# A change to a kernel

A Trainium2 kernel in raw Bass. Each change is traced through the code before it is run; then its result is given, and at the end why.

## The inputs

From the reference program:

~~~python
kernel_name = 'mk_adaln_d1_jaxref_r8_7d505d'
~~~

The reference program's inputs, by name, type and shape:

~~~text
L0_attn_X: float32 [16, 512, 128]
L0_attn_W_in: float32 [772, 128]
L0_attn_conv_w: float32 [512, 4]
L0_attn_conv_b: float32 [512]
L0_attn_dt_bias: float32 [4]
L0_attn_A_log: float32 [4]
L0_attn_D: float32 [4]
L0_attn_norm_w: float32 [256]
L0_attn_W_out: float32 [128, 256]
L0_ffn_Wg: float32 [8, 128]
L0_ffn_W1: float32 [8, 256, 128]
L0_ffn_b1: float32 [8, 256]
L0_ffn_W2: float32 [8, 256, 128]
L0_ffn_b2: float32 [8, 256]
L0_ffn_W3: float32 [8, 128, 256]
L0_ffn_b3: float32 [8, 128]
L0_c: float32 [16, 128]
L0_wmod: float32 [128, 768]
~~~

## The kernel

This version passes the check below. Parts that the changes do not touch are left out, as marked.

~~~python
import math
from contextlib import ExitStack
import concourse.bass as bass
from concourse import mybir
ALU = mybir.AluOpType
ACT = mybir.ActivationFunctionType
AX = mybir.AxisListType
F32 = mybir.dt.float32
F32R = mybir.dt.float32r
U32 = mybir.dt.uint32
I32 = mybir.dt.int32
P = 128
B = 16
L = 512
C = L // P
D = 128
# ... lines 17 to 21 left out
E = 8
FT = 2
EPS = 1e-5
SA, CA, GA, SB, CB, GB = range(6)
NP = B // 2
J = 2 * C
CS = C * 2 * NH
TR = 256
NTOK = B * L
PT = 2 * 2 * L // TR
LAG = E - 1
NTILES = NP * PT + LAG
REGION = NTOK
# ... lines 35 to 42 stand in the diff
W3R, W3T = 3, 4
W3B = FT * D + 2 * FT + D
PAY = 2 * D + 2
TABLE = (("ident", P), ("upto", P), ("after", P), ("before", P), ("expo", J), ("experts", E), ("conv_w", NCT * KC),
         ("conv_b", NCT), ("norm_w", 2), ("dt_bias", CS), ("a_log", CS), ("d_row", DI), ("ct", B), ("wg", E),
# ... lines 48 to 54 stand in the diff
        def sb(name, shape, dt=F32):
            return ctx.enter_context(nc.sbuf_tensor(name, shape, dt))
        def bank(name, n=1):
            return ctx.enter_context(nc.psum_tensor(name, [P, 512] if n == 1 else [P, n, 512], F32))
        def sem(name):
            return ctx.enter_context(nc.semaphore(name))
        table = sb("table", [P, NTABLE])
# ... lines 62 to 77 left out
        ident, upto, after, before = part["ident"], part["upto"], part["after"], part["before"]
# ... lines 79 to 81 left out
        x = sb("x", [P, XR, J, D])
        touch = sb("touch", [P, 4])
        stats = sb("stats", [P, J, 6])
        mv1, mv2 = sb("mv1", [P, J, 2]), sb("mv2", [P, J, 2])
        var1, var2 = sb("var1", [P, J]), sb("var2", [P, J])
        rstd1, rstd2 = sb("rstd1", [P, J]), sb("rstd2", [P, J])
        shift1, shift2 = sb("shift1", [P, J]), sb("shift2", [P, J])
# ... lines 89 to 127 left out
        h2 = h
        payload = sb("payload", [P, J, PAY])
# ... lines 130 to 136 left out
        wtop = sb("wtop", [P, 2, J])
# ... lines 138 to 153 left out
        begun = sb("begun", [P, 2 * PT - 1, E + 1])
        mine = sb("mine", [P, 2 * PT - 1, E])
        tile_part = sb("tile_part", [P, 2 * PT - 1, E])
        tile_sum = sb("tile_sum", [P, 2 * PT - 1])
# ... lines 158 to 190 left out
        x_in = [sem(f"x_in{k}") for k in range(XR)]
        gate_a_in, gate_b_in = (sem("gate_a_in0"), sem("gate_a_in1")), (sem("gate_b_in0"), sem("gate_b_in1"))
        vec_step = sem("vector_step")
        norm1_var, norm1_rstd, norm1_shift = sem("norm1_var"), sem("norm1_rstd"), sem("norm1_shift")
        xn_ready, xt_all, h_ready, split_h = sem("xn_ready"), sem("xn_turned"), sem("h_ready"), sem("h_split")
        dt_psum, dt_taken, neg_abs_ready, exp_neg_ready, da_ready = (sem("dt_psum"), sem("dt_taken"), sem("neg_abs_ready"),
# ... lines 197 to 209 left out
        norm2_var, norm2_rstd, norm2_shift = sem("norm2_var"), sem("norm2_rstd"), sem("norm2_shift")
        xn2_ready, h2_psum, h2_ready = sem("xn2_ready"), sem("h2_psum"), sem("h2_ready")
        h2tok_psum, h2tok_ready = sem("h2tok_psum"), sem("h2tok_ready")
        logit_psum, logit_taken, gap_ready, tanh_ready = (sem("logit_psum"), sem("logit_taken"), sem("gap_ready"),
                                                          sem("tanh_ready"))
        hots_ready, pos_psum, pos_taken, pos_ready = sem("hots_ready"), sem("pos_psum"), sem("pos_taken"), sem("pos_ready")
        scattered, pads_ready, pads_sent = sem("scattered"), sem("pads_ready"), sem("pads_sent")
        payload_ready, second_ready, seq_ready = sem("payload_ready"), sem("second_weight_ready"), sem("seq_ready")
# ... lines 218 to 225 left out
        o_psum, o_taken, ro_ready, added = sem("o_psum"), sem("o_taken"), sem("ro_ready"), sem("added")
        x1_stored, pad_set = sem("x1_stored"), sem("pad_set")
        def wait(eng, s, v):
            if v > 0:
                eng.wait_ge(s, v)
        def wide(ap, n):
            return ap.unsqueeze(2).to_broadcast([P, ap.shape[1], n])
# ... lines 233 to 239 stand in the diff
            return 0 <= t < NTILES
        def whl_at(t):
            if t < T0:
                return whl[:, t % WR, :], whl_in[t % WR], 16 * (t // WR + 1), t - WR
            k = (t - T0) % WT
            tile = (h_hi[:, :], h_lo[:, :], whl[:, T0 % WR, :], whl[:, (T0 + 1) % WR, :])[k]
            return tile, whl_tail_in[k], 16 * ((t - T0) // WT + 1), (t - WT if t - WT >= T0 else T0 + k - 2 - WR if k >= 2 else -1)
        def w3b_at(t):
            if t < T0:
                return w3b[:, t % W3R, :], w3b_in[t % W3R], 16 * (t // W3R + 1), t - W3R
            k = (t - T0) % W3T
            return (w3b_tail[k // 2][:, (k % 2) * W3B:(k % 2 + 1) * W3B], w3b_tail_in[k], 16 * ((t - T0) // W3T + 1),
                    t - W3T if t - W3T >= T0 else -1)
        def xs_at(t):
            if t < T0:
                return xs[:, t % XSR, :, :], xs_in[t % XSR], 16 * (t // XSR + 1), t - XSR
            k = (t - T0) % XST
            return (xs_tail[:, k * 2 * PAY:(k + 1) * 2 * PAY].rearrange("p (c m) -> p c m", c=2), xs_tail_in[k],
                    16 * ((t - T0) // XST + 1), t - XST if t - XST >= T0 else -1)
        def turned(t):
            return FX[:, 0:TR] if t <= T0 else T[:, t % 2, 0:TR]
        block = ctx.enter_context(nc.Block())
        @block.sync
        def _(sp_):
            xv = d["x"].rearrange("b (c p) m -> p b c m", p=P)
            ov = d["out"][0:NTOK, :].rearrange("(b c p) m -> p b c m", p=P, c=C)
            def load_x(p):
                if p >= XR:
                    sp_.wait_ge(x1_stored, 16 * (p - XR + 1))
                    sp_.wait_ge(xn2_ready, p - XR + 1)
                sp_.dma_start(x[:, p % XR, :, :].rearrange("p (k c) m -> p k c m", k=2),
                              xv[:, 2 * p:2 * p + 2, :, :]).then_inc(x_in[p % XR], 16)
            def store_x1(p):
                sp_.wait_ge(x1_ready, p + 1)
                sp_.dma_start(ov[:, 2 * p:2 * p + 2, :, :],
                              x[:, p % XR, :, :].rearrange("p (k c) m -> p k c m", k=2)).then_inc(x1_stored, 16)
# ... lines 276 to 283 left out
            def load_tile(t):
# ... lines 285 to 287 left out
                if t == T0:
                    sp_.wait_ge(z_psum, 4 * NP)
                    sp_.wait_ge(in_psum, NCT * NP)
                    sp_.wait_ge(mixed, C * NP)
                    sp_.wait_ge(xdecay_ready, (C - 1) * NP)
                    sp_.wait_ge(ya_psum, C * NP)
                    sp_.wait_ge(tok_psum, C * NP)
                p = (t + LAG) // PT
                if p < NP:
                    sp_.wait_ge(seq_ready, p + 1)
                else:
                    sp_.wait_ge(seq_ready, NP + 1)
# ... lines 300 to 307 left out
                if p < NP:
                    sp_.wait_ge(scattered, 16 * 2 * J * (p + 1))
# ... lines 310 to 313 left out
                sp_.dma_start(tile, d["rows"][bass.ds(r, TR), :].rearrange("(c p) m -> p c m", p=P)).then_inc(came, 16)
# ... lines 315 to 321 left out
            load_x(0)
            for dst, src in ((table[:, :], "table"), (wmod, "wmod"), (wout, "wout")):
                sp_.dma_start(dst, d[src]).then_inc(consts_in, 16)
            load_x(1)
# ... lines 326 to 335 left out
            load_gate_b(0)
            load_x(2)
            sp_.wait_ge(zero_ready, 1)
            sp_.wait_ge(pad_set, 1)
            sp_.dma_start(d["out"][NTOK:NTOK + TR, :].rearrange("(c p) m -> p c m", p=P),
                          zero[:, :].unsqueeze(1).to_broadcast([P, 2, D])).then_inc(dump_set, 16)
            sp_.dma_start(d["rows"][DUMP:DUMP + TR, :].rearrange("(c p) m -> p c m", p=P), pad[:, :, :]).then_inc(dump_set, 16)
# ... lines 343 to 352 stand in the diff
            for t in range(T0 + 2, NTILES):
                load_tile(t)
            sp_.wait_ge(x1_stored, 16 * NP)
            sp_.wait_ge(dump_set, 32)
            sp_.wait_ge(added, 32 * NTILES)
        @block.gpsimd
        def _(pool):
# ... lines 360 to 367 left out
            def power(dst, src, ready, n, done):
                wait(pool, ready, n)
                nc.gpsimd.tensor_tensor(out=dst[:, :], in0=src[:, :], in1=expo[:, :], op=ALU.pow).then_inc(done, 1)
            def weight_by_dt(p, c):
                wait(pool, tok_ready, C * p + c + 1)
                wait(pool, da_ready, p + 1)
                wait(pool, ya_psum, C * p + c - 1)
                nc.gpsimd.tensor_tensor(out=xdt[:, c % 2, :, :].rearrange("p k (h d) -> p k h d", h=NH),
                                        in0=tok[:, c, :, 0:DI].rearrange("p k (h d) -> p k h d", h=NH),
                                        in1=dt[:, c * J:(c + 1) * J].rearrange("p (k h) -> p k h", k=2).unsqueeze(3).to_broadcast([P, 2, NH, HD]),
                                        op=ALU.mult).then_inc(xdt_ready, 1)
            def weight_by_d(p, c):
                wait(pool, y_ready, C * p + c - 1)
                nc.gpsimd.tensor_tensor(out=xskip[:, c % 2, :, :], in0=tok[:, c, :, 0:DI],
                                        in1=d_row.unsqueeze(1).to_broadcast([P, 2, DI]), op=ALU.mult).then_inc(xskip_ready, 1)
            def weight_by_decay(p, c):
# ... lines 384 to 403 left out
                                        op=ALU.mult).then_inc(wo_ready, 1)
            def scatter(p, n):
                k, j = divmod(n, J)
                if n == 0:
                    pool.wait_ge(payload_ready, p + 1)
                    pool.wait_ge(pos_ready, p + 1)
                if n == J:
# ... lines 411 to 416 stand in the diff
                    pool.wait_ge(dump_set, 32)
                pool.indirect_dma_start(d["rows"], bass.IndirectOffsetOnAxis(ap=pad_pos[:, n // 2, n % 2:n % 2 + 1], axis=0),
                                        pad[:, n % 2, :], None).then_inc(pads_sent, 16)
            def add_out(t):
                pool.wait_ge(ro_ready, t + 1)
                pool.wait_ge(added, 32 * t) if t > 0 else pool.wait_ge(dump_set, 32)
                pool.wait_ge(x1_stored, 16 * min((t + LAG) // PT + 1, NP))
                tile, came, n, _ = xs_at(t)
                pool.wait_ge(came, n)
                for c in range(2):
                    pool.indirect_dma_start(d["out"], bass.IndirectOffsetOnAxis(ap=tile[:, c, PAY - 1:PAY].bitcast(U32), axis=0),
# ... lines 428 to 476 stand in the diff
            nc.scalar.activation(exp_a[:, :], a_log, ACT.Exp).then_inc(s_act, 1)
            nc.scalar.activation(cs[:, :], ct[:, :], ACT.Silu).then_inc(s_cs, 1)
            act.wait_ge(s_mod, 1)
            for r in (SA, SB):
                nc.scalar.activation(mod[:, r, :], FG[:, r * B:(r + 1) * B], ACT.Copy)
            for r in (CA, CB):
                last = nc.scalar.activation(mod[:, r, :], FG[:, r * B:(r + 1) * B], ACT.Copy, bias=1.0)
# ... lines 484 to 489 left out
            def normalise(src, rstd, shift, ready, n, done):
                wait(act, ready, n)
                for j in range(J):
                    last = nc.scalar.activation(xn[:, j, :], src[:, j, :], ACT.Identity, bias=shift[:, j:j + 1],
                                                scale=rstd[:, j:j + 1])
                last.then_inc(done, 1)
            def modulate(dst, r_shift, r_scale, p, psum, done):
                act.wait_ge(psum, p + 1)
                for k in range(2):
                    b = 2 * p + k
                    last = nc.scalar.activation(dst[:, k * L:(k + 1) * L], T[:, k, :], ACT.Identity,
                                                bias=mod[:, r_shift, b:b + 1], scale=mod[:, r_scale, b:b + 1])
                last.then_inc(done, 1)
            def take_tokens(p, c):
                act.wait_ge(tok_psum, C * p + c + 1)
                nc.scalar.activation(tok[:, c, :, :], T[:, :, 0:DI + P], ACT.Copy).then_inc(tok_ready, 1)
            def squares(p, c):
                act.wait_ge(y_ready, C * p + c + 1)
                for k in range(2):
                    last = nc.scalar.activation(square[:, c, k, :], y[:, c % 2, k, :], ACT.Square,
                                                accum_out=ss[:, k * C + c:k * C + c + 1])
                last.then_inc(sq_ready, 1)
            def take_yt(p, c):
                act.wait_ge(yt_psum, C * p + c + 1)
                nc.scalar.activation(yt[:, c, :, :].rearrange("p k e -> p (k e)"), S[:, :], ACT.Copy).then_inc(yt_ready, 1)
            def conv_first(f, t):
                act.wait_ge(in_psum, NCT * f + t + 1)
                nc.scalar.activation(xbc[:, t, :, :], T[:, :, :], ACT.Identity, bias=conv_b[:, t:t + 1],
                                     scale=conv_w[:, t * KC + KC - 1:t * KC + KC]).then_inc(tap0, 1)
            def conv_silu(f, t):
                act.wait_ge(tapped, NCT * f + t + 1)
                nc.scalar.activation(xbc[:, t, :, :], xbc[:, t, :, :], ACT.Silu).then_inc(silued, 1)
            def z_silu(f, m):
# ... lines 523 to 529 left out
            def exponentials(f):
# ... lines 531 to 553 left out
            def load_payload(p):
                act.wait_ge(h2tok_psum, p + 1)
                wait(act, scattered, 16 * 2 * J * p)
                nc.scalar.activation(payload[:, :, 0:D], T[:, :, :].rearrange("p k (c m) -> p (k c) m", c=C),
                                     ACT.Copy).then_inc(h2tok_ready, 1)
                act.wait_ge(gate_b_in[p % 2], 16 * (p // 2 + 1))
                for k in range(2):
                    last = nc.scalar.activation(payload[:, k * C:(k + 1) * C, D:2 * D],
# ... lines 562 to 642 stand in the diff
                if is_tile(t + 2):
                    expert_input(t + 2)
        @block.vector
        def _(vec):
            count = [0]
            def link(ins):
                count[0] += 1
                ins.then_inc(vec_step, 1)
                vec.wait_ge(vec_step, count[0])
# ... lines 652 to 676 left out
            def stats_of(src, k):
                for j in range(k * C, (k + 1) * C):
                    last = nc.vector.bn_stats(stats[:, j, :], src[:, j, :])
                return last
            def variance(mv, var, done):
                nc.vector.tensor_copy(touch[:, 0:1], stats[:, 0, 0:1])
                for j in range(J):
                    last = nc.vector.bn_aggr(mv[:, j, :], stats[:, j, :])
                link(last)
                nc.vector.tensor_scalar(var[:, :], mv[:, :, 1], EPS, None, ALU.add).then_inc(done, 1)
            def shift_of(mv, rstd, shift, ready, n, done):
                vec.wait_ge(ready, n)
                nc.vector.scalar_tensor_tensor(out=shift[:, :], in0=mv[:, :, 0], scalar=-1.0, in1=rstd[:, :],
                                               op0=ALU.mult, op1=ALU.mult).then_inc(done, 1)
            def split_input(f):
                vec.wait_ge(h_ready, f + 1)
                link(nc.vector.tensor_copy(h_hi[:, :], h[:, :]))
                nc.vector.tensor_tensor(out=h_lo[:, :], in0=h[:, :], in1=h_hi[:, :].bitcast(F32),
                                        op=ALU.subtract).then_inc(split_h, 1)
            def softplus_exponent(f):
                vec.wait_ge(dt_psum, f + 1)
                nc.vector.tensor_tensor(out=raw[:, :], in0=S[:, 0:CS], in1=dt_bias, op=ALU.add).then_inc(dt_taken, 1)
                vec.wait_ge(dt_taken, f + 1)
                nc.vector.scalar_tensor_tensor(out=neg_abs[:, :], in0=raw[:, :], scalar=-1.0, in1=raw[:, :],
                                               op0=ALU.mult, op1=ALU.min).then_inc(neg_abs_ready, 1)
# ... lines 702 to 719 left out
            def conv_taps(f, t):
# ... lines 721 to 733 left out
            def mix_chunk(p, c):
                wait(vec, decayed, J * (p + 1))
                wait(vec, gm_ready, p + 1)
                wait(vec, ya_psum, C * p + c - 1)
                nc.vector.tensor_tensor(out=mix[:, c % 2, :, :, :], in0=decay[:, c, :, :, :],
                                        in1=gm[:, :, c, :].unsqueeze(2).to_broadcast([P, 2, NH, P]),
                                        op=ALU.mult).then_inc(mixed, 1)
# ... lines 741 to 755 left out
            def y_chunk(p, c):
# ... lines 757 to 781 left out
            def mean_square(p):
                vec.wait_ge(sq_ready, C * (p + 1))
                nc.vector.tensor_scalar(ms[:, :], ss[:, :], 1.0 / DI, EPS, ALU.mult, ALU.add).then_inc(ms_ready, 1)
            def residual(p):
                vec.wait_ge(rstdy_ready, p + 1)
                vec.wait_ge(out_psum, p + 1)
                for j in range(J):
                    last = nc.vector.scalar_tensor_tensor(out=x[:, p % XR, j, :], in0=T[:, j // C, (j % C) * D:(j % C + 1) * D],
                                                          scalar=rstdy[:, j:j + 1], in1=x[:, p % XR, j, :],
# ... lines 791 to 799 stand in the diff
                    last = nc.vector.max(top[:, j, :], logit[:, j, :])
                link(last)
                nc.vector.tensor_tensor(out=gap[:, :], in0=top[:, :, 0], in1=top[:, :, 1], op=ALU.subtract).then_inc(gap_ready, 1)
                for j in range(J):
                    last = nc.vector.max_index(topi[:, j, :], top[:, j, :], logit[:, j, :])
                link(last)
                link(nc.vector.tensor_copy(topf[:, :, :], topi[:, :, 0:2].rearrange("p j k -> p k j")))
# ... lines 807 to 844 left out
            def rows(p):
# ... lines 846 to 856 left out
                wait(vec, scattered, 16 * 2 * J * p)
                vec.wait_ge(tanh_ready, p + 1)
                nc.vector.tensor_scalar(wtop[:, 1, :], tanh[:, :], -0.5, 0.5, ALU.mult, ALU.add)
                nc.vector.tensor_scalar(payload[:, :, 2 * D], tanh[:, :], 0.5, 0.5, ALU.mult, ALU.add)
                nc.vector.tensor_scalar(payload[:, :, 2 * D + 1].bitcast(U32), part["token"], float(p * 2 * L), None, ALU.add)
                nc.vector.tensor_copy(pos[:, :, :], posf[:, :, :]).then_inc(pos_ready, 1)
            def new_tiles(p):
# ... lines 864 to 866 left out
                first = max(PT * p - LAG, 0)
                n = PT * (p + 1) - first
# ... lines 869 to 871 left out
            def last_tiles():
# ... lines 873 to 876 left out
                first = NP * PT - LAG
# ... lines 878 to 884 left out
                link(nc.vector.tensor_scalar(pad_end[:, :], tiles_of[:, :], float(TR), None, ALU.mult))
                link(nc.vector.tensor_tensor(out=pad_in[:, :, :], in0=pad_row[:, :, :], in1=wide(pad_end[:, :], 2), op=ALU.is_lt))
                link(nc.vector.tensor_tensor(out=pad_row[:, :, :], in0=pad_row[:, :, :], in1=wide(part["region"], 2), op=ALU.add))
                link(nc.vector.tensor_scalar(seq_part[:, 0:2, :].rearrange("p a b -> p (a b)"), part["pad_dump"],
                                             float(DUMP - NTOK), None, ALU.add))
                dump = seq_part[:, 0:2, :].rearrange("p a b -> p (a b)").rearrange("p (e k) -> p e k", e=E)
                link(nc.vector.tensor_tensor(out=pad_row[:, :, :], in0=pad_row[:, :, :], in1=dump, op=ALU.subtract))
# ... lines 892 to 900 stand in the diff
                                        op=ALU.subtract).then_inc(xl_ready, 1)
            def expert_hidden(t):
                vec.wait_ge(sg_ready, t + 1)
                vec.wait_ge(uv_psum, t + 1)
                wait(vec, o_psum, t - 1)
                w = w3b_at(t)[0]
# ... lines 907 to 911 left out
            def expert_out(t):
# ... lines 913 to 915 left out
                                        in1=w[:, FT * D + 2 * FT:].unsqueeze(1).to_broadcast([P, 2, D]),
                                        op=ALU.add).then_inc(o_taken, 1)
                vec.wait_ge(o_taken, t + 1)
                wait(vec, added, 32 * (t - 1))
                for c in range(2):
                    last = nc.vector.scalar_tensor_tensor(out=ro[:, t % 2, c, :], in0=osum[:, c, :], scalar=rows_in[:, c, 2 * D:2 * D + 1],
# ... lines 922 to 928 stand in the diff
                    if is_tile(t):
                        expert_hidden(t)
                    if is_tile(t + 1):
                        expert_low(t + 1)
                if K is not None:
                    if s == 0:
                        masked_g(K)
# ... lines 936 to 982 stand in the diff
                        stats_of(x[:, H % XR, :, :], 0)
                        link(stats_of(x[:, H % XR, :, :], 1))
                        variance(mv1, var1, norm1_var)
                        if H == 0:
                            split_win()
                            set_pads()
# ... lines 989 to 1006 stand in the diff
        @block.tensor
        def _(pe):
            back = {}
            def take(name):
                if name in back:
                    pe.wait_ge(*back[name])
# ... lines 1013 to 1017 left out
            for r in (SA, CA, SB, CB):
# ... lines 1019 to 1026 left out
            def turn_norm1(f):
                pe.wait_ge(xn_ready, f + 1)
                take("T")
                for j in range(J):
                    last = nc.tensor.transpose(T[:, j // C, (j % C) * P:(j % C + 1) * P], xn[:, j, :], ident)
                last.then_inc(xt_all, 1)
                back["T"] = (h_ready, f + 1)
            def time_steps(f):
                pe.wait_ge(h_ready, f + 1)
# ... lines 1036 to 1041 left out
                last.then_inc(dt_psum, 1)
                back["S"] = (dt_taken, f + 1)
            def project_in(f, t):
                if t == 0:
                    pe.wait_ge(split_h, f + 1)
# ... lines 1047 to 1055 left out
            def project_z(f, m):
# ... lines 1057 to 1070 left out
            def segments(f, m):
                name = ("YA", "YB")[m % 2]
                pe.wait_ge(mda_ready, C * f + m // 2 + 1)
                take(name)
                nc.tensor.matmul((YA, YB)[m % 2][:, :], after, mda[:, m // 2, (m % 2) * NH:(m % 2 + 1) * NH, :].rearrange("p h t -> p (h t)"),
                                 start=True, stop=True).then_inc(seg_psum, 1)
                back[name] = (decayed, J * f + m + 1)
# ... lines 1078 to 1086 left out
            def to_tokens(p, c):
                take("T")
                for k in range(2):
                    for n in range(3):
                        last = nc.tensor.transpose(T[:, k, n * P:(n + 1) * P], xbc[:, n, k, c * P:(c + 1) * P], ident)
                last.then_inc(tok_psum, 1)
                back["T"] = (tok_ready, C * p + c + 1)
            def intra(p, c):
# ... lines 1095 to 1104 left out
            def inter(p, c):
# ... lines 1106 to 1112 left out
            def new_state(p, c):
# ... lines 1114 to 1120 left out
            def turn_y(p, c):
# ... lines 1122 to 1140 left out
            def turn_norm2(p):
                take("T")
                pe.wait_ge(xn2_ready, p + 1)
                for j in range(J):
                    last = nc.tensor.transpose(T[:, j // C, (j % C) * P:(j % C + 1) * P], xn[:, j, :], ident)
                last.then_inc(h2_psum, 1)
                back["T"] = (h2_ready, p + 1)
            def turn_h2(p):
                take("T")
                for j in range(J):
                    last = nc.tensor.transpose(T[:, j // C, (j % C) * P:(j % C + 1) * P], h2[:, j * P:(j + 1) * P], ident)
                last.then_inc(h2tok_psum, 1)
                back["T"] = (h2tok_ready, p + 1)
            def logits(p):
                pe.wait_ge(h2_ready, p + 1)
                take("S")
                for j in range(J):
                    last = nc.tensor.matmul(S[:, j * E:(j + 1) * E], h2[:, j * P:(j + 1) * P], wg, start=True, stop=True)
                last.then_inc(logit_psum, 1)
                back["S"] = (logit_taken, p + 1)
            def ranks(p):
# ... lines 1162 to 1169 left out
            def expert_turn(t):
                tile, came, n, _ = xs_at(t)
                pe.wait_ge(came, n)
                name = "FX" if t <= T0 else "T"
                if t == T0 + 2:
                    pass
                elif t > T0 + 2:
# ... lines 1177 to 1183 left out
                if t <= T0:
# ... lines 1185 to 1197 left out
            def expert_down(t):
                pe.wait_ge(hid_ready, t + 1)
                tile, came, n, _ = w3b_at(t)
                pe.wait_ge(came, n)
                take("FX")
                for c in range(2):
                    for f in range(FT):
                        last = nc.tensor.matmul(FX[:, TR + c * D:TR + (c + 1) * D], hid[:, t % 2, f, c * P:(c + 1) * P],
                                                tile[:, f * D:(f + 1) * D], start=(f == 0), stop=(f == FT - 1))
# ... lines 1207 to 1213 stand in the diff
                    if s == 0:
# ... lines 1215 to 1254 stand in the diff
                    expert_down(t)
# ... lines 1256 to 1296 stand in the diff
                if is_tile(t + 2):
                    expert_turn(t + 2)
                if t > T0:
                    expert_down(t - 1)
            expert_down(NTILES - 1)
def kernel(**inputs):
    import numpy as np
# ... lines 1304 to 1347 left out
    aps = {k: nc.dram_tensor(f"in_{k}", v.shape, mybir.dt.from_np(v.dtype), kind="ExternalInput").ap() for k, v in data.items()}
    aps["gates"] = nc.dram_tensor("gates", (B, 2 * D), F32, kind="Internal").ap()
    aps["whl"] = nc.dram_tensor("whl_dram", (E, P, 4 * FT * P), F32, kind="Internal").ap()
    aps["rows"] = nc.dram_tensor("rows", (DUMP + E * TR, PAY), F32, kind="Internal").ap()
    aps["out"] = nc.dram_tensor("out", (NTOK + TR, D), F32, kind="ExternalOutput").ap()
# ... lines 1353 to 1355 left out
~~~

## The check

Each version is built for the chip and then run in the instruction-level simulator with its race detector on. The run must end, and the outputs must be finite and agree with the reference within bounds. A version can fail by a data race, a semaphore race, a deadlock, NaN or inf, wrong values, a read of memory that it has not written, or a refusal by the build. The simulator fills memory that was never written with NaN and refuses most reads of bytes that still belong to an earlier tile. The race detector takes semaphore waits and drains, with what follows from them, as order. Queue order serves between TensorE's matmuls and transposes, except in the row-tile case below; on another engine it does not order a compute instruction's write after an earlier compute instruction's read, whatever the distance. It also counts as data races, when nothing orders them, two engines on one PSUM bank and 32-partition quadrant, reads included; two matmuls from different row tiles of one tiling mode into one bank and quadrant; and two Pool instructions in which different Q7 cores both read or both write the same 16 partitions, the cores being counted from each operand's start partition. A wait on an engine's compute instruction covers its earlier compute instructions. Most reads of SBUF or PSUM bytes last written under another tensor's name are refused, padding included.

## Change 1, to the kernel above

~~~diff
--- before.py
+++ after.py
@@ -35,8 +35,8 @@
 KT = REGION // TR
 DUMP = E * REGION
 SLOTS = 16
-STEP0 = 2 * PT + 3
-T0 = NP * PT - STEP0
+STEP0 = 3 * PT - 1
+T0 = (NP + 1) * PT - STEP0
 XR = 3
 XSR, XST = 4, 7
 WR, WT = 2, 4
@@ -48,7 +48,7 @@
          ("wdt", NH), ("steps", KT), ("lower", (E + 1) * E), ("tile_no", NTILES), ("region", E), ("token", J),
          ("pad", 2), ("pad_dump", 2 * E))
 NTABLE = sum(n for _, n in TABLE)
-SCATTERS = {0: 2, 1: 2, 2: 2, 3: 2, 4: 4, 5: 4}
+SCATTERS = {11: 1, 12: 4, 13: 3, 14: 4, 15: 4}
 def program(nc, d):
     ctx = ExitStack()
     with ctx:
@@ -233,7 +233,7 @@
         def pair_of(i, shift):
             return i + shift if 0 <= i + shift < NP else None
         def steps():
-            for i in range(-2, NP):
+            for i in range(-2, NP + 1):
                 for s in range(12 if i < -1 else 0, SLOTS):
                     yield i, s, PT * i + s // 2 - STEP0
         def is_tile(t):
@@ -343,10 +343,10 @@
             for i, s, t in steps():
                 if s % 2 == 1 and is_tile(t + 2):
                     load_tile(t + 2)
-                if s == 12 and 0 <= i < NP:
-                    store_x1(i)
-                if s == 13 and XR <= i + 3 < NP:
-                    load_x(i + 3)
+                if s == 0 and 0 <= i - 1 < NP:
+                    store_x1(i - 1)
+                if s == 2 and XR <= i + 2 < NP:
+                    load_x(i + 2)
                 if s == 8 and 1 <= i + 1 < NP:
                     load_gate_a(i + 1)
                     load_gate_b(i + 1)
@@ -411,6 +411,9 @@
                     pool.wait_ge(second_ready, p + 1)
                 pool.indirect_dma_start(d["rows"], bass.IndirectOffsetOnAxis(ap=pos[:, k, j:j + 1], axis=0),
                                         payload[:, j, :], None).then_inc(scattered, 16)
+            def second_weight(p):
+                pool.wait_ge(scattered, 16 * 2 * J * p + 16 * J)
+                nc.gpsimd.tensor_copy(payload[:, :, 2 * D], wtop[:, 1, :]).then_inc(second_ready, 1)
             def send_pad(n):
                 if n == 0:
                     pool.wait_ge(pads_ready, 1)
@@ -428,49 +431,48 @@
                                             ro[:, t % 2, c, :], None, compute_op=ALU.add).then_inc(added, 16)
             sent = 0
             for i, s, t in steps():
-                K, F, H = pair_of(i, 0), pair_of(i, 1), pair_of(i, 2)
+                K, F, H, R = pair_of(i, 0), pair_of(i, 1), pair_of(i, 2), pair_of(i, -1)
+                if R is not None and s == 0:
+                    power(rstd2, var2, norm2_var, R + 1, norm2_rstd)
                 if K is not None:
-                    if s < C:
-                        weight_by_dt(K, s)
-                    if s < C - 1:
-                        weight_by_decay(K, s)
-                    if s < C:
-                        weight_by_d(K, s)
-                    if s == 3:
+                    if s in (0, 1, 3, 5):
+                        weight_by_dt(K, (s + 1) // 2)
+                    if s in (0, 1, 4):
+                        weight_by_decay(K, (s + 1) // 2)
+                    if s in (0, 1, 4, 7):
+                        weight_by_d(K, (0, 1, 4, 7).index(s))
+                    if s == 6:
                         gated_wo(K)
-                    if s == 8:
+                    if s == 13:
                         power(rstdy, ms, ms_ready, K + 1, rstdy_ready)
-                    if s == 10:
-                        power(rstd2, var2, norm2_var, K + 1, norm2_rstd)
                 if H is not None and s == 13:
                     wait(pool, xn_ready, H)
                     power(rstd1, var1, norm1_var, H + 1, norm1_rstd)
                 if F is not None:
-                    if s == 4:
+                    if s == 3:
                         pool.wait_ge(neg_abs_ready, F + 1)
                         nc.gpsimd.tensor_tensor(out=exp_neg[:, :], in0=euler[:, :], in1=neg_abs[:, :],
                                                 op=ALU.pow).then_inc(exp_neg_ready, 1)
-                    if s == 7:
-                        for c in range(C):
+                    if s in (9, 10):
+                        for c in (2 * s - 18, 2 * s - 17):
                             masked_da(F, c)
                 if s % 2 == 1 and is_tile(t - 1):
                     add_out(t - 1)
                 if i == -1 and s < E:
                     split_low(s)
-                if pair_of(i, -1) is not None:
+                if R is not None:
                     for _n in range(SCATTERS.get(s, 0)):
-                        scatter(i - 1, sent % (2 * J))
+                        if sent % (2 * J) == J:
+                            second_weight(R)
+                        scatter(R, sent % (2 * J))
                         sent += 1
-            for n in range(J):
-                scatter(NP - 1, n)
+            for n in range(8):
+                send_pad(n)
             add_out(T0 - 1)
-            for n in range(J, 2 * J):
-                scatter(NP - 1, n)
+            for n in range(8, 2 * E):
+                send_pad(n)
             for t in range(T0, NTILES):
                 add_out(t)
-                if (t - T0) < 4:
-                    for n in range(4 * (t - T0), 4 * (t - T0) + 4):
-                        send_pad(n)
         @block.scalar
         def _(act):
             act.wait_ge(consts_in, 16 * 3)
@@ -562,81 +564,77 @@
                                                 gate_b[:, p % 2, k, :].unsqueeze(1).to_broadcast([P, C, D]), ACT.Copy)
                 last.then_inc(payload_ready, 1)
             for i, s, t in steps():
-                K, F, H = pair_of(i, 0), pair_of(i, 1), pair_of(i, 2)
+                K, F, H, R = pair_of(i, 0), pair_of(i, 1), pair_of(i, 2), pair_of(i, -1)
                 if i == -1 and s < E:
                     split_high(s)
                 if s % 2 == 1 and is_tile(t + 1):
                     expert_input(t + 1)
-                if K is not None:
-                    if s == 1:
-                        take_tokens(K, 1)
-                        take_tokens(K, 2)
-                    if s == 2:
-                        take_tokens(K, 3)
-                    if s == 4:
+                if s == 1 and K is not None:
+                    take_tokens(K, 1)
+                if s == 2 and R is not None:
+                    normalise(x[:, R % XR, :, :], rstd2, shift2, norm2_shift, R + 1, xn2_ready)
+                if s == 4:
+                    if R is not None:
+                        act.wait_ge(split_h, min(R + 3, NP))
+                        act.wait_ge(dt_psum, min(R + 3, NP))
+                        modulate(h2, SB, CB, R, h2_psum, h2_ready)
+                    if F is not None:
+                        conv_first(F, 0)
+                    if K is not None:
                         squares(K, 0)
-                if F is not None:
-                    if s == 3:
-                        conv_first(F, 0)
-                    if s == 5:
-                        conv_first(F, 1)
-                    if s == 7:
+                if s == 6 and F is not None:
+                    conv_silu(F, 0)
+                if s == 7 and F is not None:
+                    conv_first(F, 1)
+                if s == 8:
+                    if K is not None:
+                        squares(K, 1)
+                        take_yt(K, 0)
+                    if F is not None:
+                        conv_silu(F, 1)
+                if s == 9:
+                    if F is not None:
                         conv_first(F, 2)
-                if K is not None:
-                    if s == 5:
-                        take_yt(K, 0)
-                    if s == 6:
+                    if K is not None:
                         take_yt(K, 1)
-                    if s == 7:
+                        squares(K, 2)
+                if s == 10:
+                    if K is not None:
                         take_yt(K, 2)
-                if F is not None:
-                    if s == 5:
-                        conv_silu(F, 0)
-                    if s == 7:
-                        conv_silu(F, 1)
-                if K is not None:
-                    if s == 5:
-                        squares(K, 1)
-                    if s == 7:
-                        squares(K, 2)
-                    if s == 8:
+                    if F is not None:
+                        conv_silu(F, 2)
+                if s == 11:
+                    if F is not None:
+                        conv_first(F, 3)
+                    if K is not None:
                         squares(K, 3)
                         take_yt(K, 3)
-                if F is not None:
-                    if s == 8:
+                    if F is not None:
                         z_silu(F, 0)
-                    if s == 9:
-                        z_silu(F, 3)
-                    if s == 10:
-                        conv_first(F, 3)
-                    if s == 12:
-                        conv_silu(F, 3)
-                if K is not None:
-                    if s == 13:
-                        modulate(h2, SB, CB, K, h2_psum, h2_ready)
-                    if s == 14:
-                        load_payload(K)
-                if H is not None:
-                    if s == 15:
-                        modulate(h, SA, CA, H, xt_all, h_ready)
+                if s == 12 and F is not None:
+                    z_silu(F, 1)
+                    z_silu(F, 2)
+                    z_silu(F, 3)
+                    conv_silu(F, 3)
+                if s == 14 and H is not None:
+                    normalise(x[:, H % XR, :, :], rstd1, shift1, norm1_shift, H + 1, xn_ready)
+                if s == 15 and H is not None:
+                    modulate(h, SA, CA, H, xt_all, h_ready)
                 if s % 2 == 0 and is_tile(t):
                     expert_silu(t)
-                if K is not None and s == 0:
+                if s == 0 and K is not None:
                     take_tokens(K, 0)
-                if F is not None:
-                    if s == 8:
-                        z_silu(F, 1)
-                        z_silu(F, 2)
-                        conv_silu(F, 2)
-                    if s == 10:
-                        exponentials(F)
-                if K is not None and s == 12:
-                    normalise(x[:, K % XR, :, :], rstd2, shift2, norm2_shift, K + 1, xn2_ready)
-                if H is not None and s == 14:
-                    normalise(x[:, H % XR, :, :], rstd1, shift1, norm1_shift, H + 1, xn_ready)
-                if K is not None and s == 15:
-                    act.wait_ge(gap_ready, K + 1)
+                if s == 1 and K is not None:
+                    take_tokens(K, 2)
+                if s == 2 and K is not None:
+                    take_tokens(K, 3)
+                if s == 6 and R is not None:
+                    load_payload(R)
+                if s == 9 and R is not None:
+                    act.wait_ge(gap_ready, R + 1)
                     nc.scalar.activation(tanh[:, :], gap[:, :], ACT.Tanh, scale=0.5).then_inc(tanh_ready, 1)
+                if s == 14 and F is not None:
+                    exponentials(F)
             expert_input(T0 + 1)
             for t in range(T0, NTILES):
                 expert_silu(t)
@@ -791,9 +789,10 @@
                                                           op0=ALU.mult, op1=ALU.add)
                 last.then_inc(x1_ready, 1)
                 vec.wait_ge(x1_ready, p + 1)
-            def top_two(p):
+            def take_logits(p):
                 vec.wait_ge(logit_psum, p + 1)
                 nc.vector.tensor_copy(logit[:, :, :].rearrange("p c e -> p (c e)"), S[:, 0:J * E]).then_inc(logit_taken, 1)
+            def top_two(p):
                 vec.wait_ge(logit_taken, p + 1)
                 nc.vector.tensor_copy(touch[:, 1:2], logit[:, 0, 0:1])
                 for j in range(J):
@@ -892,9 +891,6 @@
                 link(nc.vector.tensor_tensor(out=pad_row[:, :, :], in0=pad_row[:, :, :], in1=pad_in[:, :, :], op=ALU.mult))
                 link(nc.vector.tensor_tensor(out=pad_row[:, :, :], in0=pad_row[:, :, :], in1=dump, op=ALU.add))
                 nc.vector.tensor_copy(pad_pos[:, :, :], pad_row[:, :, :]).then_inc(pads_ready, 1)
-            def second_weight(p):
-                vec.wait_ge(scattered, 16 * 2 * J * p + 16 * J)
-                nc.vector.tensor_copy(payload[:, :, 2 * D], wtop[:, 1, :]).then_inc(second_ready, 1)
             def expert_low(t):
                 vec.wait_ge(xh_ready, t + 1)
                 nc.vector.tensor_tensor(out=xl[:, t % 2, :], in0=turned(t), in1=xh[:, t % 2, :].bitcast(F32),
@@ -922,7 +918,7 @@
                                                           in1=rows_in[:, c, D:2 * D], op0=ALU.mult, op1=ALU.mult)
                 last.then_inc(ro_ready, 1)
             for i, s, t in steps():
-                K, F, H = pair_of(i, 0), pair_of(i, 1), pair_of(i, 2)
+                K, F, H, R = pair_of(i, 0), pair_of(i, 1), pair_of(i, 2), pair_of(i, -1)
                 if s % 2 == 0 and is_tile(t - 1):
                     expert_out(t - 1)
                 if s % 2 == 1:
@@ -936,47 +932,43 @@
                         mix_chunk(K, 0)
                     if s == 1:
                         mix_chunk(K, 1)
-                    if s == 2:
+                if R is not None and s == 1:
+                    shift_of(mv2, rstd2, shift2, norm2_rstd, R + 1, norm2_shift)
+                if F is not None and s == 2:
+                    split_input(F)
+                    softplus_exponent(F)
+                if K is not None:
+                    if s == 3:
                         y_chunk(K, 0)
                         mix_chunk(K, 2)
+                    if s == 4:
                         next_state(K, 0)
-                    if s == 3:
+                    if s == 5:
+                        mix_chunk(K, 3)
+                    if s == 6:
                         next_state(K, 1)
-                        mix_chunk(K, 3)
-                if F is not None:
-                    if s == 0:
-                        split_input(F)
-                        softplus_exponent(F)
-                    if s == 4:
-                        conv_taps(F, 0)
-                if K is not None:
-                    if s == 4:
                         y_chunk(K, 1)
-                    if s == 5:
+                    if s == 8:
                         next_state(K, 2)
                         y_chunk(K, 2)
+                    if s == 10:
+                        y_chunk(K, 3)
+                if R is not None and s == 6:
+                    take_logits(R)
+                if F is not None:
+                    if s in (5, 7, 9, 11):
+                        if s == 11 and R is not None:
+                            rows(R)
+                        conv_taps(F, (s - 5) // 2)
                     if s == 7:
-                        y_chunk(K, 3)
-                if pair_of(i, -1) is not None and s == 4:
-                    second_weight(i - 1)
-                if F is not None:
-                    if s == 6:
-                        conv_taps(F, 1)
                         softplus_rest(F)
-                if K is not None and s == 8:
-                    mean_square(K)
-                if F is not None and s == 8:
-                    conv_taps(F, 2)
-                if K is not None:
-                    if s == 10:
-                        residual(K)
-                        stats_of(x[:, K % XR, :, :], 0)
-                        link(stats_of(x[:, K % XR, :, :], 1))
-                        variance(mv2, var2, norm2_var)
-                    if s == 11:
-                        shift_of(mv2, rstd2, shift2, norm2_rstd, K + 1, norm2_shift)
-                if F is not None and s == 11:
-                    conv_taps(F, 3)
+                elif R is not None and s == 11:
+                    rows(R)
+                if R is not None:
+                    if s == 8:
+                        top_two(R)
+                    if s == 12:
+                        new_tiles(R)
                 if H is not None:
                     if s == 12:
                         vec.wait_ge(x_in[H % XR], 16 * (H // XR + 1))
@@ -989,18 +981,19 @@
                     if s == 13:
                         shift_of(mv1, rstd1, shift1, norm1_rstd, H + 1, norm1_shift)
                 if K is not None:
+                    if s == 12:
+                        mean_square(K)
                     if s == 14:
-                        top_two(K)
+                        residual(K)
+                        stats_of(x[:, K % XR, :, :], 0)
                     if s == 15:
-                        rows(K)
-                        new_tiles(K)
+                        link(stats_of(x[:, K % XR, :, :], 1))
+                        variance(mv2, var2, norm2_var)
             last_tiles()
             expert_low(T0 + 1)
             for t in range(T0, NTILES):
                 expert_out(t - 1)
                 expert_hidden(t)
-                if t == T0:
-                    second_weight(NP - 1)
                 if is_tile(t + 2):
                     expert_low(t + 2)
             expert_out(NTILES - 1)
@@ -1207,7 +1200,7 @@
                 last.then_inc(o_psum, 1)
                 back["FX"] = (o_taken, t + 1)
             for i, s, t in steps():
-                K, F, H = pair_of(i, 0), pair_of(i, 1), pair_of(i, 2)
+                K, F, H, R = pair_of(i, 0), pair_of(i, 1), pair_of(i, 2), pair_of(i, -1)
                 if s % 2 == 1 and is_tile(t + 1):
                     expert_turn(t + 1)
                 if K is not None:
@@ -1215,40 +1208,35 @@
                         attention(K)
                     if s == 1:
                         to_tokens(K, 1)
-                        to_tokens(K, 2)
                     if s == 2:
-                        to_tokens(K, 3)
                         intra(K, 0)
-                if F is not None:
+                if F is not None and s == 1:
+                    time_steps(F)
+                if R is not None:
                     if s == 3:
-                        project_in(F, 0)
+                        turn_norm2(R)
+                    if s == 6:
+                        turn_h2(R)
+                        logits(R)
+                if F is not None and s in (4, 7, 9, 11):
+                    project_in(F, (4, 7, 9, 11).index(s))
+                if K is not None:
                     if s == 5:
-                        project_in(F, 1)
-                if K is not None:
-                    if s == 3:
-                        intra(K, 1)
-                    if s == 4:
-                        inter(K, 1)
-                    if s == 5:
-                        turn_y(K, 0)
-                    if s == 6:
-                        intra(K, 3)
-                        turn_y(K, 1)
-                if F is not None and s == 7:
-                    project_in(F, 2)
-                if K is not None:
+                        new_state(K, 1)
                     if s == 7:
-                        turn_y(K, 2)
-                    if s == 9:
+                        new_state(K, 2)
+                    if s in (9, 10, 11):
+                        turn_y(K, s - 8)
+                    if s == 13:
                         project_out(K)
                 if F is not None:
-                    if s == 8:
+                    if s == 11:
                         project_z(F, 0)
-                    if s == 10:
-                        project_in(F, 3)
-                    if s == 11:
-                        for m in range(4, J):
-                            segments(F, m)
+                    if s == 12:
+                        project_z(F, 2)
+                        project_z(F, 3)
+                if H is not None and s == 15:
+                    turn_norm1(H)
                 if s % 2 == 0 and is_tile(t):
                     expert_up(t)
                 if s % 2 == 1 and is_tile(t):
@@ -1256,41 +1244,38 @@
                 if K is not None:
                     if s == 0:
                         to_tokens(K, 0)
+                    if s == 1:
+                        to_tokens(K, 2)
                     if s == 2:
+                        to_tokens(K, 3)
+                    if s == 3:
                         new_state(K, 0)
-                    if s == 3:
-                        new_state(K, 1)
                     if s == 4:
+                        intra(K, 1)
+                    if s == 5:
+                        inter(K, 1)
+                    if s == 6:
                         intra(K, 2)
-                    if s == 5:
+                    if s == 7:
+                        turn_y(K, 0)
                         inter(K, 2)
-                        new_state(K, 2)
-                    if s == 6:
+                    if s == 8:
+                        intra(K, 3)
+                    if s == 9:
                         inter(K, 3)
-                    if s == 7:
-                        turn_y(K, 3)
+                if R is not None and s == 10:
+                    ranks(R)
                 if F is not None:
-                    if s == 8:
+                    if s == 11:
                         project_z(F, 1)
-                        project_z(F, 2)
-                    if s == 9:
-                        project_z(F, 3)
-                    if s == 10:
+                    if s == 12:
                         edges(F)
-                        for m in range(4):
+                    if s == 13:
+                        for m in range(2):
                             segments(F, m)
-                if K is not None:
-                    if s == 12:
-                        turn_norm2(K)
-                    if s == 13:
-                        turn_h2(K)
-                        logits(K)
-                if H is not None and s == 14:
-                    turn_norm1(H)
-                if K is not None and s == 15:
-                    ranks(K)
-                if H is not None and s == 15:
-                    time_steps(H)
+                    if s == 14:
+                        for m in range(2, J):
+                            segments(F, m)
             expert_turn(T0 + 1)
             for t in range(T0, NTILES):
                 expert_up(t)
~~~

### Trace

1. The diff, hunk by hunk.
 - Constants: STEP0 19 -> 23, T0 45 -> 49; SCATTERS moves to slots 11-15; `steps()` gains i = 8.
 - SP: `store_x1` and `load_x` move to slots 0 and 2.
 - Pool: gains `second_weight` (wtop, payload, second_ready); the dt, decay and d weightings, the exp_neg power, `masked_da` and the norm powers are re-slotted; pads are sent before `add_out(T0 - 1)`.
 - Scalar: norm2, payload and tanh work moves to R = i-1; `modulate` of h2 gains waits on split_h and dt_psum; conv, z and exponentials are re-slotted.
 - Vector: `take_logits` is split from `top_two`; `rows` and `new_tiles` serve R; residual and stats go to 14/15.
 - PE: turns, projections, state work and segments are re-slotted over banks T, S, YA, YB.

2. Tile numbers. PT = 8, NP = 8, NTILES = 71. The last step (8,15) gives t = 64+7-23 = 48 = T0-1, which matches `add_out(T0 - 1)` and the tail at T0. `load_tile(t + 2)` at (i,13) loads 8i-15, whose p = (8i-8)//8 = i-1 = R. `load_tile(T0)` falls at (8,13) and `load_tile(50)` at (8,15); the tail starts at T0+2 = 51. The numbering is consistent.

3. Scatter count: 1+4+3+4+4 = 16 = 2J. After slot 13, sent % 16 = 8, so `second_weight(R)` runs at slot 14. It waits scattered >= 256p+128, the full total issued so far, so no later DMA can fill the count. The `scatter` at n == J waits second_ready p+1, already issued by Pool itself. wtop was written on Vector before pos_ready, which Pool took at n = 0. The next write of wtop[:,1] follows `wait(vec, scattered, 16 * 2 * J * p)`, and those scatters followed second_ready. Operands are SBUF only, legal on Pool.

4. Can SP at (i,13) hang, since it wants 256(R+1) while the scatters end at Pool (i,15)? Pool at 15 needs `add_out(t-1)`, which needs expert_out from Vector slot 14, x1_stored 16(i-1), and its own scatters. PE at (i,15) needs the tile loaded at (i,13), but no Pool scatter needs PE slot 15. Payload comes from Scalar slot 6 and pos from Vector slot 11. The chain drains. At i = 8 the pads wait for `last_tiles`; Vector reaches it after the loop with no wait on those pads in the printed lines.

5. h is shared with h2. `modulate(h2)` at (i,4) overwrites the h of F = i+1. R+3 = i+2 requires split_h and dt_psum of exactly that F, from Vector slot 2 and PE slot 1; at i = 7 and 8 the min gives 8. The h for H at slot 15 waits xt_all from PE slot 15, after `turn_h2` and `logits` at PE slot 6. h_hi/h_lo are rewritten at (i,2) after h_ready, behind PE (i-1,15), later than `project_z` at 12.

6. xn, rstd2, shift2. xn for norm2 at (i,2) follows the xt_all wait at (i-1,15); xn for norm1 at 14 follows h2_psum at 4. rstd2 at Pool (i,0) waits norm2_var from Vector (i-1,15); that Vector already took logit_psum at (i-1,6), which follows h2_ready and so Scalar's normalise. Ordered.

7. x ring: `load_x(i+2)` replaces pair i-1 in its slot. It waits x1_stored 16i, given by `store_x1(i-1)` at (i,0), and xn2_ready i, given at Scalar (i,2). First i = 1 loads pair 3; last i = 5 loads pair 7. H reads it at (i,12). Stats: the `link` on bn_aggr in slot 12 orders the overwrite in slot 14, and the one in slot 15 covers both halves.

8. Pool inputs without their own wait: `weight_by_d` reads tok with no tok_ready. dt is at slots 0,1,3,5 for c = 0..3, d at 0,1,4,7, decay at 0,1,4 for 0..2. Each d(c) comes after dt(c), which waited tok_ready. d(3) waits y_ready 4K+2, given by `y_chunk(K,1)` at Vector 6. dt(3) waits ya_psum 4K+2 from PE slot 4. No cycle.

9. Does `softplus_rest(F)` at Vector 7 overwrite dt while Pool still reads it in `weight_by_dt(K,3)` at slot 5? exp_neg_ready is now raised at Pool slot 3, before dt(3); earlier it came at slot 4, after dt(3) at 3, and so covered it. Vector's waits for mixing, logits and conv up to slot 7 reach Pool only about slot 3. Closure therefore needs a wait inside `softplus_rest`, whose lines are left out. This stays an open risk, not a finding.

10. Bank S: time_steps (1), new_state (3, 5, 7), logits (6, back logit_taken), turn_y, ranks (10), turn_y(K,3) (11), edges (12). If ranks holds S, the wait is on rows at Vector 11, which needs only tanh from Scalar 9, PE slot 10 and old scatters; `expert_hidden` ahead of it needs PE slot 10. No cycle. Splitting off `take_logits` at 6 frees S for new_state(K,2) at 7.

11. Bank T: attention 0, tokens 0-2, turn_norm2 3 (h2_ready, Scalar 4), project_in 4, turn_h2 6 (h2tok_ready, Scalar 6), project_in 7, 9, 11, project_out 13, turn_norm1 15. Scalar drains each in that order. The second part of Scalar 6 follows expert_silu, whose expert_up on PE 6 sits after turn_h2 and logits, so nothing blocks.

12. Chunk order: new_state 3,5,7 against next_state 4,6,8; inter 5,7,9 after each; y_chunk 3,6,8,10; turn_y 7,9,10,11. y slot 0 is rewritten at Vector 8 after turn_y(K,0) at 7, slot 1 at 10 after turn_y(K,1) at 9. `segments(F,2)` at PE 14 waits on decayed, from exponentials at Scalar 14, whose earlier expert_silu needs PE's earlier expert_up.

13. gate_b: loaded for i+1 at (i,8), replacing R's half, which Scalar reads at (i,6); the load's wait is left out, but the order permits a payload_ready wait. `rows` runs once at 11 through either branch, before `conv_taps(F,3)`.

14. Forecast: the printed lines show counts, slots and waits that agree, with no cycle. The riskiest access is the shared h overwrite at (i,4), closed by `act.wait_ge(split_h, min(R + 3, NP))` and the dt_psum line beside it. The remaining doubt is dt in step 9, which would be a data race. A pass is the likelier result.

Verdict before the run: it passes the check (chance of passing: 64 in 100).

### Result

The version passed the check.

## Why change 1 passed

A near version deadlocked:

~~~text
DeadlockException: Deadlock detected!
simulate(): machine quiescent with 9 timeline(s) still parked — deadlock:
  Core 0: ACT waits for PE, PE waits for DVE, DVE waits for ACT.
  Core 0: ACT is stuck at I-4997 (Activation, kernel.py:516): yt_psum (Sem167) is 14 and must be >= 15. PE I-10564 (Matmult, kernel.py:1120) would add 1, but comes 4 instructions after I-10560, where PE is stuck; 17 more instructions would add to it.
  Core 0: PE is stuck at I-10560 (EventSemaphore, just before kernel.py:1120): pos_taken (Sem188) is 2 and must be >= 3. DVE I-7116 (TensorTensor, kernel.py:849) would add 1, but comes 7 instructions after I-7106, where DVE is stuck; 5 more instructions would add to it.
[cut]
~~~

From that version to this one:

~~~diff
--- before.py
+++ after.py
@@ -1219,6 +1219,4 @@
                         turn_h2(R)
                         logits(R)
-                    if s == 10:
-                        ranks(R)
                 if F is not None and s in (4, 7, 9, 11):
                     project_in(F, (4, 7, 9, 11).index(s))
@@ -1266,4 +1264,6 @@
                     if s == 9:
                         inter(K, 3)
+                if R is not None and s == 10:
+                    ranks(R)
                 if F is not None:
                     if s == 11:
~~~

The fragile place is bank S on PE in slot 10. `ranks(R)` takes S, and the next user must wait for `pos_taken`, which Vector raises only in `rows(R)` at slot 11. Vector first runs `expert_hidden(t)` there, with `vec.wait_ge(sg_ready, t + 1)`. Scalar's `expert_silu(t)` is in slot 10, after `take_yt(K, 2)`, which needs `turn_y(K, 2)` from PE.

This version issues `turn_y(K, s - 8)` and `expert_up(t)` before the late `if R is not None and s == 10: ranks(R)`. Scalar can therefore finish slot 10, Vector reaches `rows`, and only `turn_y(K, 3)` waits for S.

The near version had `ranks(R)` ahead of `turn_y(K, 2)`. Its message fits i = 3. ACT needs `yt_psum` 15 = 4·3+2+1, and PE needs `pos_taken` 3, the count for R = 2. DVE is stuck 7 instructions before the increment. Its own line is cut, but the likely wait is `sg_ready` for tile 8·3+5-23 = 6. At i = 2 the same slot gives t = -2, no tile, which explains why two pairs got through. The deciding rule, in-order issue with blocking waits closing a ring, comes from the code and the message.

On a chip. No chip run of this version is shown, and a pass in the simulator leaves that open.

The trace in hindsight. The forecast was right. Step 10 looked at the deciding place but closed it on an incomplete list. It counted `expert_hidden` ahead of `rows` as one that "needs PE slot 10", which is incomplete: `expert_hidden(t)` also waits `sg_ready` t+1, from Scalar slot 10 behind `take_yt(K, 2)`. Step 10 never named that `ranks` must follow `turn_y(K, 2)`. Step 11 is false where it says that Scalar drains every use of bank T: `residual` on Vector reads the result of `project_out` from T. Step 1 is half false on the pads: eight of the sixteen are sent before `add_out(T0 - 1)` and eight after it. The other printed counts recompute correctly. Step 9 left `dt` open on the omitted lines of `softplus_rest`; the pass shows no race there in the simulator, though the closing line stays unseen. Step 13 rested on the omitted wait of the gate_b load, and step 12 on the omitted body of `exponentials`.

To carry over. When work sharing a PSUM bank is re-slotted on PE, list every wait that the bank's releasing engine meets before the release, including interleaved tile work. Then check that none depends on a PE instruction issued behind PE's next wait for that bank.
